# Graph attention joined with a selective state-space scan and feed-forward layer

A Trainium2 kernel in raw Bass, and a series of changes to it. Each change is traced through the code, then its result is given.

A first block gathers node rows for each pair of edge tiles, normalises them with `bn_stats` and `bn_aggr`, and scatter-adds attention sums into the DRAM table `agg`. A second block walks chunks of 512 nodes, and in each period chunk c+1 is prepared ("pre"), chunk c is scanned over 16 states ("scan") and chunk c-1 is finished ("post"). Buffers such as `X`, `DT` and `DTX` have a ring of three slots, chosen by `rings(r)`. Each engine runs its own stream, and order between instructions comes mostly from `Steps`: every listed name adds one to a semaphore when its instruction is done, and a wait for a name in chunk c asks for `(c + AHEAD) * len(self.names) + self.place[name]`. The counts hold only while each name is signalled once per chunk, in the listed order.

## The inputs

The reference program's inputs, by name, type and shape:

~~~text
x: float32 [50000, 256]
src: int32 [12500]
dst: int32 [12500]
edge_weight: float32 [12500]
node_vec: float32 [50000]
L0_gnn_gat_w: float32 [256, 256]
L0_gnn_gat_a_src: float32 [4, 64]
L0_gnn_gat_a_tgt: float32 [4, 64]
L0_gnn_gat_b: float32 [256]
L0_gnn_ln_local_g: float32 [256]
L0_gnn_ln_local_b: float32 [256]
L0_gnn_ln_global_g: float32 [256]
L0_gnn_ln_global_b: float32 [256]
L0_gnn_ln2_g: float32 [256]
L0_gnn_ln2_b: float32 [256]
L0_gnn_in_proj_w: float32 [512, 256]
L0_gnn_conv_w: float32 [256, 4]
L0_gnn_conv_b: float32 [256]
L0_gnn_x_proj_w: float32 [48, 256]
L0_gnn_dt_proj_w: float32 [256, 16]
L0_gnn_dt_proj_b: float32 [256]
L0_gnn_A_log: float32 [256, 16]
L0_gnn_D_param: float32 [256]
L0_gnn_out_proj_w: float32 [256, 256]
L0_gnn_wl: float32 [256, 256]
L0_gnn_wg: float32 [256, 256]
L0_gnn_ff1_w: float32 [512, 256]
L0_gnn_ff1_b: float32 [512]
L0_gnn_ff2_w: float32 [256, 512]
L0_gnn_ff2_b: float32 [256]
~~~

## The kernel

This version passes the check below. Parts that the changes do not touch are left out, as marked.

~~~python
from contextlib import ExitStack
import concourse.bass as bass
from concourse import mybir
ALU = mybir.AluOpType
ACT = mybir.ActivationFunctionType
AX_X = mybir.AxisListType.X
F32 = mybir.dt.float32
BF16 = mybir.dt.bfloat16
I32 = mybir.dt.int32
RMAX = bass.bass_isa.ReduceOp.max
P = 128
D = 256
HALVES = D // P
NH, FOUT = 4, 64
AW = D + NH
NS = 16
RANK = 16
TAPS = 4
CH = 512
SUB = CH // P
PLACES = P * CH
FF = 2 * D
EPS = 1e-5
BIG = 3.4028234e38
FAR = -3.0e38
LN_MAX = 1e18
SMALL = 1 / 256
AHEAD = 3
class Steps:
    def __init__(self, sem, names):
        self.sem, self.names = sem, names.split()
        self.place = {name: i + 1 for i, name in enumerate(self.names)}
    def start(self, eng):
        eng.sem_inc(self.sem, AHEAD * len(self.names))
    def at(self, c, name):
        return (c + AHEAD) * len(self.names) + self.place[name]
    def wait(self, eng, c, name):
        eng.wait_ge(self.sem, self.at(c, name))
    def done(self, ins, name):
        assert name in self.place
        ins.then_inc(self.sem, 1)
def build(nc, a, out):
    N = a["x"].shape[0]
    E = a["src"].shape[0]
    NC = -(-N // CH)
    ET = -(-E // P)
    ET += ET % 2
    NPAD = -(-(N + P) // P) * P
    assert N < PLACES and NC >= 5 and (NC - 2) % 3 == 0
    agg = nc.dram_tensor("agg_table", (NPAD, AW), F32, kind="Internal").ap()
    with ExitStack() as ctx:
        ctx.enter_context(nc.allow_non_contiguous_dma(reason="vectors by channel, a few hundred words each"))
        def sb(name, shape, dt=F32, c=ctx):
            return c.enter_context(nc.sbuf_tensor(name, shape, dt))
        def sem(name):
            return ctx.enter_context(nc.semaphore(name))
        s_alone = sem("s_alone")
        def alone(eng):
            eng.sem_inc(s_alone, 1)
        ident = sb("ident", [P, P])
        eps_c = sb("eps_c", [P, 1])
        one_c = sb("one_c", [P, 1])
        mhalf_c = sb("mhalf_c", [P, 1])
        ones_row = sb("ones_row", [1, P])
        in_w = sb("in_w", [P, HALVES, 2 * D])
        xp_w = sb("xp_w", [P, HALVES, 2 * NS + RANK])
        dt_w = sb("dt_w", [2 * NS + RANK, D])
        out_w = sb("out_w", [P, HALVES, D])
        wl_w = sb("wl_w", [P, HALVES, D])
# ... lines 70 to 73 left out
        LLG, LLB, LGG, LGB, DTB, DPR, CVB = range(7)
# ... lines 75 to 83 left out
        with p1:
            def s1(name, shape, dt=F32):
                return sb(name, shape, dt, p1)
            gat_wT = s1("gat_wT", [P, HALVES, D])
# ... lines 88 to 127 left out
            KI = s1("KI", [P, 2, 2, CH])
# ... lines 129 to 136 left out
            ps_deg = p1.enter_context(nc.psum_tensor("ps_deg", [P, CH], F32))
            ps_T = [p1.enter_context(nc.psum_tensor(f"ps_T{i}", [P, CH], F32)) for i in range(2)]
            ps_M = [p1.enter_context(nc.psum_tensor(f"ps_M{i}", [P, CH], F32)) for i in range(2)]
            ps_S = [p1.enter_context(nc.psum_tensor(f"ps_S{i}", [P, CH], F32)) for i in range(2)]
# ... lines 141 to 166 left out
            def whole(tile):
                return tile[tuple([slice(None)] * len(tile.shape))]
            def by_half(ap):
                return ap.rearrange("(k p) n -> p k n", p=P)
# ... lines 171 to 179 left out
            N_LOADS = len(weight_loads) + len(col_loads) + len(row_loads) + 2 + 2 * NH
# ... lines 181 to 190 left out
            KEY_BITS, ROW_BITS = 16, 9
            plan, cur, dve_ops, stages, turns = [], 0, 0, 0, 0
            def add(kind, k, dist, ops):
                nonlocal cur, dve_ops, stages, turns
                plan.append(dict(kind=kind, k=k, dist=dist, cur=cur, begin=dve_ops, end=dve_ops + ops,
                                 stages=stages, turns=turns))
                dve_ops += ops
                if kind == "stage":
                    stages += 1
                if kind == "turn":
                    turns += 1
                if kind != "sign":
                    cur = 1 - cur
# ... lines 204 to 217 left out
            def _(sp):
                sp.wait_ge(s_const, C_DST)
                for tile, name in ((src_i, "src"), (dst_i, "dst")):
                    if full_e:
                        sp.dma_start(tile[0:full_e, :], a[name][0:full_e * ET].rearrange("(p t) -> p t", t=ET))\
                          .then_inc(s_edges, 16)
                    if rest_e:
                        sp.dma_start(tile[full_e:full_e + 1, 0:rest_e],
                                     a[name][full_e * ET:E].rearrange("(p t) -> p t", p=1)).then_inc(s_edges, 16)
                sp.wait_ge(s_const, C_ABLK)
                for h in range(NH):
                    rows_h = slice(h * FOUT % P, h * FOUT % P + FOUT)
                    for j, name in enumerate(("gat_a_src", "gat_a_tgt")):
                        sp.dma_start(a_blk[rows_h, h * FOUT // P, j, h:h + 1],
                                     a[name][h, :].rearrange("(f o) -> f o", o=1)).then_inc(s_weights, 16)
                sp.wait_ge(s_const, C_KEYS)
                sp.dma_start(KI[0:full_n, 0, 0, :], a["noise"][0:full_n * CH].rearrange("(p t) -> p t", t=CH))\
                  .then_inc(s_noise, 16)
                if rest_n:
                    sp.dma_start(KI[full_n:full_n + 1, 0, 0, 0:rest_n],
                                 a["noise"][full_n * CH:N].rearrange("(p t) -> p t", p=1)).then_inc(s_noise, 16)
                for i in range(0, table_len, zero_len):
                    m = min(zero_len, table_len - i)
                    sp.dma_start(table[:, i:i + m], zeros[:, 0:m]).then_inc(s_table, 16)
                sp.wait_ge(s_table, 16 * table_dmas)
            @block.gpsimd
            def _(pool):
                ea_pool.start(pool)
                nc.gpsimd.memset(eps_c[:, :], EPS).then_inc(s_const, 1)
                nc.gpsimd.memset(ones_row[:, :], 1.0).then_inc(s_const, 1)
                nc.gpsimd.iota(iota_row[:, :], [[1, CH]], base=0, channel_multiplier=0,
                               allow_small_or_imprecise_dtypes=True).then_inc(s_const, 1)
                nc.gpsimd.iota(dump_f[:, :], [[1, 1]], base=N, channel_multiplier=1,
                               allow_small_or_imprecise_dtypes=True).then_inc(s_const, 1)
                nc.gpsimd.iota(part_i[:, :], [[1, ET]], base=0, channel_multiplier=ET).then_inc(s_const, 1)
                nc.gpsimd.memset(src_i[:, :], PLACES - 1).then_inc(s_const, 1)
                nc.gpsimd.memset(dst_i[:, :], N).then_inc(s_const, 1)
                nc.gpsimd.memset(zeros[:, :], 0.0).then_inc(s_const, 1)
                nc.gpsimd.memset(zeros_b[:, :], 0.0).then_inc(s_const, 1)
                nc.gpsimd.memset(a_blk[:, :, :, :], 0.0).then_inc(s_const, 1)
                nc.gpsimd.memset(KI[:, 0, 0, :], BIG).then_inc(s_const, 1)
                nc.gpsimd.iota(KI[:, 0, 1, :], [[1, CH]], base=0, channel_multiplier=CH,
                               allow_small_or_imprecise_dtypes=True).then_inc(s_const, 1)
                nc.gpsimd.iota(pl_i[:, :], [[1, CH]], base=0, channel_multiplier=CH).then_inc(s_const, 1)
                nc.gpsimd.memset(ident[:, :], 0.0)
                nc.gpsimd.memset(low_tri[:, :], 1.0)
                nc.gpsimd.memset(xe[:, :, :, :], 0.0)
                nc.gpsimd.memset(sel[:, :, :], 0.0).then_inc(s_const, 1)
                pool.wait_ge(s_const, C_MEM)
                nc.gpsimd.affine_select(out=ident[:, :], in_=ident[:, :], compare_op=ALU.not_equal, fill=1.0,
                                        base=0, pattern=[[-1, P]], channel_multiplier=1).then_inc(s_const, 1)
                nc.gpsimd.affine_select(out=low_tri[:, :], in_=low_tri[:, :], compare_op=ALU.is_gt, fill=0.0,
                                        base=0, pattern=[[-1, P]], channel_multiplier=1).then_inc(s_const, 1)
                for part in range(3):
                    pool.wait_ge(s_const, C_TRI + part)
                    nc.gpsimd.affine_select(out=sel[:, :, :], in_=sel[:, :, :], compare_op=ALU.not_equal, fill=1.0,
                                            base=-2 * NS * part, pattern=[[-1, 2 * NS], [0, P]],
                                            channel_multiplier=1).then_inc(s_const, 1)
                pool.wait_ge(s_edges, 16 * edge_dmas)
                with pool.Fori(0, ET // 2) as i:
                    ea_act.wait(pool, i - 1, "relu1")
                    ea_dve.wait(pool, i - 1, "stats")
                    nc.gpsimd.tensor_copy(ecur[:, :, 0], src_i[:, bass.ds(i * 2, 2)])
                    ea_pool.done(nc.gpsimd.tensor_copy(ecur[:, :, 1], dst_i[:, bass.ds(i * 2, 2)]), "idx")
                    ea_pool.wait(pool, i, "idx")
                    alone(pool)
                    for b in range(2):
                        for j in range(2):
                            nc.gpsimd.indirect_dma_start(
                                xe[:, b, j, :], None, a["x"], bass.IndirectOffsetOnAxis(ecur[:, b, j:j + 1], 0),
                                bounds_check=N - 1, oob_is_err=False).then_inc(s_gath, 16)
                pool.wait_ge(s_max, 4)
                nc.gpsimd.partition_all_reduce(emax[:, 1:2], emax[:, 0:1], P, RMAX).then_inc(s_max, 1)
                pool.wait_ge(s_table, 16 * table_dmas)
                with pool.Fori(0, ET // 2) as i:
                    for b in range(2):
                        eb_act.wait(pool, i, f"sum{b}")
                        eb_dve.wait(pool, i, "idx")
                        pool.wait_ge(s_scat[1 - b], (i + b) * 16)
                        alone(pool)
                        nc.gpsimd.indirect_dma_start(
                            agg, bass.IndirectOffsetOnAxis(eidx[:, b:b + 1], 0), esum[:, b, :], None,
                            bounds_check=NPAD - 1, oob_is_err=True, compute_op=ALU.add).then_inc(s_scat[b], 16)
                for b in range(2):
                    pool.wait_ge(s_scat[b], 16 * (ET // 2))
            @block.scalar
            def _(act):
                nc.scalar.preload_act_table_set("natural_log_exp_and_others")
                ea_act.start(act)
                eb_act.start(act)
                for tile, source in weight_loads:
                    act.dma_start(whole(tile), source).then_inc(s_weights, 16)
                act.dma_start(dt_w[2 * NS:2 * NS + RANK, :], a["dt_projT"]).then_inc(s_weights, 16)
                act.dma_start(ff1_b[:, :], a["ff1_b"].rearrange("(k p) -> p k", p=P)).then_inc(s_weights, 16)
# ... lines 312 to 324 left out
                nc.scalar.copy(row_bc[:, 2, :], ps_S[1][:, 0:D]).then_inc(s_prep_act, 1)
                act.wait_ge(s_const, C_EPS)
                with act.Fori(0, ET // 2) as i:
                    ea_dve.wait(act, i, "aggr")
                    ea_act.done(nc.scalar.activation(ers[:, :], emv[:, :, 1], ACT.Ln, bias=eps_c[:, :]), "ln")
                    ea_act.wait(act, i, "ln")
                    ea_act.done(nc.scalar.activation(ers[:, :], ers[:, :], ACT.Exp, scale=-0.5), "rstd")
                    ea_dve.wait(act, i, "nmr")
                    for b in range(2):
                        ea_pe.wait(act, i - 1, f"T{b}")
# ... lines 335 to 349 left out
                act.wait_ge(s_max, 6)
                nc.scalar.activation(eexp[:, :, :], elog[:, :, :], ACT.Exp, bias=emax[:, 2:3]).then_inc(s_max, 1)
                with act.Fori(0, ET // 2) as i:
                    for b in range(2):
# ... lines 354 to 437 left out
            def _(dve):
                ea_dve.start(dve)
                eb_dve.start(dve)
                dve.wait_ge(s_edges, 16 * edge_dmas)
                dve.wait_ge(s_const, C_SEL)
                nc.vector.tensor_single_scalar(eidx_hi[:, :], src_i[:, :], 9, ALU.logical_shift_right)
                nc.vector.tensor_single_scalar(eidx_lo[:, :], src_i[:, :], CH - 1, ALU.bitwise_and)
# ... lines 445 to 451 left out
                with dve.Fori(0, ET // 2) as i:
                    dve.wait_ge(s_gath, (i + 1) * 64)
                    ea_act.wait(dve, i - 1, "ln")
                    for q in range(4):
                        last = nc.vector.bn_stats(est[:, q, :], xe[:, q // 2, q % 2, :])
                    ea_dve.done(last, "stats")
                    ea_dve.wait(dve, i, "stats")
                    alone(dve)
                    for q in range(4):
                        last = nc.vector.bn_aggr(emv[:, q, :], est[:, q, :])
                    ea_dve.done(last, "aggr")
                    ea_act.wait(dve, i, "rstd")
                    ea_act.wait(dve, i - 1, "relu1")
                    ea_dve.done(nc.vector.scalar_tensor_tensor(enm[:, :], emv[:, :, 0], -1.0, ers[:, :], ALU.mult,
# ... lines 466 to 516 left out
                def step(ins):
                    nonlocal ops
                    ops += 1
                    ins.then_inc(s_sort, 1)
# ... lines 521 to 552 left out
                        def sides(ap):
                            v = ap.rearrange("p x (g two d) -> p x g two d", two=2, d=d)
                            return v[:, :, :, 0, :], v[:, :, :, 1, :]
                        def half(ap):
                            return ap.rearrange("p (g d) -> p g d", d=d)
# ... lines 558 to 575 left out
        NRING = 3
        X = sb("X", [P, NRING, SUB, D])
        H0 = sb("H0", [P, NRING, SUB, D])
        idx = sb("idx", [P, NRING, SUB], I32)
        XS = sb("XS", [P, NRING, 2 * HALVES, CH])
        DT = sb("DT", [P, NRING, HALVES, CH])
        DTX = sb("DTX", [P, NRING, HALVES, CH])
        BC3 = sb("BC3", [3 * 2 * NS, NRING, CH], BF16)
        H0T = sb("H0T", [P, HALVES, CH])
        XCP = sb("XCP", [P, HALVES, TAPS - 1 + CH])
        AZ = sb("AZ", [P, 2 * HALVES, CH])
        EX = sb("EX", [P, 2 * HALVES, CH])
        R1 = sb("R1", [2 * NS, CH])
        MID = sb("MID", [2 * NS, CH], BF16)
        DTR = sb("DTR", [2 * NS + RANK, CH])
# ... lines 591 to 594 left out
        BS = sb("BS", [P, 2, CH])
        DB = sb("DB", [P, 2, HALVES, CH])
        HS = sb("HS", [P, 2, HALVES, CH])
        GS = sb("GS", [P, 2, HALVES, CH])
        last_h = sb("last_h", [P, NS, HALVES])
        AG = sb("AG", [P, SUB, AW])
        XB = sb("XB", [P, SUB, D])
        F1 = sb("F1", [P, FF // P, CH])
        YV = F1[:, 0:HALVES, :]
        HG = F1[:, HALVES:, :].rearrange("p h (u n) -> p (h u) n", n=D)
        RS = sb("RS", [P, SUB, D])
        DIFF = RS[:, :, :].rearrange("p (h u) n -> p h (u n)", h=HALVES)
        LV = sb("LV", [P, SUB, D])
        OUT = LV
        LM = sb("LM", [P, SUB, D])
        GT = LM[:, :, :].rearrange("p (h u) n -> p h (u n)", h=HALVES)
        HAT = sb("HAT", [P, HALVES, CH])
        HLT = sb("HLT", [P, HALVES, CH])
# ... lines 613 to 617 left out
        PSY = ctx.enter_context(nc.psum_tensor("PSY", [P, HALVES, CH], F32))
        PSA = ctx.enter_context(nc.psum_tensor("PSA", [P, HALVES, CH], F32))
        PSB = ctx.enter_context(nc.psum_tensor("PSB", [P, CH], F32))
        PSC = ctx.enter_context(nc.psum_tensor("PSC", [P, CH], F32))
        PSW = [ctx.enter_context(nc.psum_tensor(f"PSW{i}", [P, CH], F32)) for i in range(2)]
        s_x = sem("s_x")
        s_ag = sem("s_ag")
        s_out = sem("s_out")
        s_main = sem("s_main")
        r_pool = Steps(sem("r_pool"), "idx tu series")
        r_act = Steps(sem("r_act"), "ln rstd relu h0T0 h0T1 in0 in1 in2 in3 e lnp sig dtr abs0 rel0 abs1 rel1 u w sq t L")
        r_dve = Steps(sem("r_dve"), "stats aggr nmr carry c0 c1 c2 c3 guard silu hi r1 mid mids lo corr lsum small pick dt dtx")
        r_pe = Steps(sem("r_pe"), "h0T0 h0T1 in0 in1 in2 in3 dbc dt0 dt1")
        DVE_B = [n for n in range(NS) if n % 4 == 2]
        POOL_B = [n for n in range(NS) if n not in DVE_B]
        def states(*names, of=range(NS)):
            return " ".join(f"{x}{n}" for n in of for x in names)
        c_pe_b = Steps(sem("c_pe_b"), states("B"))
# ... lines 636 to 647 left out
        PRE, POST = "pre", "post"
# ... lines 649 to 662 left out
        def bank(section, what):
            return [u[1:3] for u in uses].index((section, what)) % 2
        block = ctx.enter_context(nc.Block())
        def periods(eng, slot):
            def period(c, r, pre, scan, post):
                for n in range(NS):
                    slot(c, r, n, pre, scan, post)
            period(-1, NRING - 1, True, False, False)
            period(0, 0, True, True, False)
            with eng.Fori(0, (NC - 2) // 3) as i:
                for j in range(3):
                    period(i * 3 + (1 + j), (1 + j) % NRING, True, True, True)
            period(NC - 1, (NC - 1) % NRING, False, True, True)
            period(NC, NC % NRING, False, False, True)
        def rings(r):
            return (r + 1) % NRING, r, (r - 1) % NRING
        def back(c, n, k):
            return (c, n - k) if n >= k else (c - 1, n - k + NS)
        def wait_db(eng, c, n):
            (c_db_dve if n in DVE_B else c_db_pool).wait(eng, c, f"db{n}")
        def leads(n, pre, scan):
            return (scan and n < NS - 1) or (pre and n == NS - 1)
        def after(c, n, rp, rs):
            return (c, n + 1, rs) if n < NS - 1 else (c + 1, 0, rp)
        @block.gpsimd
        def _(pool):
            for st in (r_pool, o_pool):
                st.start(pool)
            c_db_pool.start(pool)
            nc.gpsimd.memset(one_c[:, :], 1.0)
            nc.gpsimd.memset(mhalf_c[:, :], -0.5)
            nc.gpsimd.memset(last_h[:, :, :], 0.0)
            nc.gpsimd.memset(XCP[:, :, :], 0.0)
            nc.gpsimd.memset(X[:, :, :, :], 0.0)
            nc.gpsimd.memset(AG[:, :, :], 0.0).then_inc(s_main, 1)
            pool.wait_ge(s_main, 1)
            def gather(dst, table, r, s, bound):
                return nc.gpsimd.indirect_dma_start(dst, None, table, bass.IndirectOffsetOnAxis(idx[:, r, s:s + 1], 0),
                                                    bounds_check=bound, oob_is_err=False)
            def slot(c, r, n, pre, scan, post):
                rp, rs, ro = rings(r)
                if leads(n, pre, scan):
                    c1, n1, r1 = after(c, n, rp, rs)
                    if n1 in POOL_B:
                        if n1 == 0:
                            r_dve.wait(pool, c1, "dtx")
                        c_act_b.wait(pool, c1, f"B{n1}")
                        cb, nb = back(c1, n1, 2)
                        c_dve.wait(pool, cb, f"s1_{nb}")
                        alone(pool)
                        c_db_pool.done(nc.gpsimd.tensor_tensor(
                            DB[:, n1 % 2, :, :], DTX[:, r1, :, :],
                            BS[:, n1 % 2, :].unsqueeze(1).broadcast_to([P, HALVES, CH]), ALU.mult), f"db{n1}")
                if n == 0 and pre:
                    o_dve.wait(pool, c - 2, "fo")
                    o_pool.wait(pool, c - 2, "xb")
                    if post:
                        pool.wait_ge(s_out, (c - 1) * (16 * SUB))
                    r_pool.done(nc.gpsimd.tensor_copy(idx[:, rp, :].rearrange("p (s o) -> p s o", o=1),
                                                      perm[:, :, bass.ds(c + 1, 1)]), "idx")
                    r_pool.wait(pool, c + 1, "idx")
                    alone(pool)
                    for s in range(SUB):
                        gather(X[:, rp, s, :], a["x"], rp, s, N - 1).then_inc(s_x, 16)
                if n == 1 and post:
                    o_dve.wait(pool, c - 2, "loc")
                    alone(pool)
                    for s in range(SUB):
                        gather(AG[:, s, :], agg, ro, s, N - 1).then_inc(s_ag, 16)
                if n == 2 and post:
                    o_dve.wait(pool, c - 2, "locs")
                    alone(pool)
                    o_pool.done(nc.gpsimd.tensor_tensor(HG[:, :, :], H0[:, ro, :, :],
# ... lines 736 to 742 left out
                                                        ALU.add), "xb")
                if n == 7 and post:
                    o_act.wait(pool, c - 1, "hLT1")
                    o_dve.wait(pool, c - 2, "gm")
                    alone(pool)
                    o_pool.done(nc.gpsimd.tensor_tensor(DIFF[:, :, :], HLT[:, :, :], HAT[:, :, :], ALU.subtract), "diff")
                if n == 11 and pre:
                    r_act.wait(pool, c + 1, "t")
                    alone(pool)
                    r_pool.done(nc.gpsimd.tensor_tensor(DT[:, rp, :, :], DT[:, rp, :, :], DTX[:, rp, :, :], ALU.mult), "tu")
                    r_pool.wait(pool, c + 1, "tu")
                    alone(pool)
                    r_pool.done(nc.gpsimd.tensor_tensor(DT[:, rp, :, :], DT[:, rp, :, :], EX[:, 0:2, :], ALU.add), "series")
                if n == NS - 1 and post:
                    o_dve.wait(pool, c - 1, "fo")
                    alone(pool)
                    for s in range(SUB):
                        nc.gpsimd.indirect_dma_start(
                            out, bass.IndirectOffsetOnAxis(idx[:, ro, s:s + 1], 0), OUT[:, s, :], None,
                            bounds_check=N - 1, oob_is_err=False).then_inc(s_out, 16)
            periods(pool, slot)
            pool.wait_ge(s_out, NC * SUB * 16)
        @block.scalar
        def _(act):
            nc.scalar.preload_act_table_set("natural_log_exp_and_others")
            for st in (r_act, c_act_b, c_act_a, o_act):
                st.start(act)
            def slot(c, r, n, pre, scan, post):
                rp, rs, ro = rings(r)
                cp, co = c + 1, c - 1
                if scan:
                    for h in range(HALVES):
                        cb, nb = back(c, n, 1)
                        c_dve.wait(act, cb, f"s{h}_{nb}")
                        if n == 0 and h == 0:
                            r_dve.wait(act, c, "dt")
                        c_act_a.done(nc.scalar.activation(PSA[:, h, :], DT[:, rs, h, :], ACT.Exp,
                                                          scale=a_neg[:, h, n:n + 1]), f"a{h}_{n}")
                if leads(n, pre, scan):
                    c1, n1, _ = after(c, n, rp, rs)
                    if n1 in POOL_B:
                        c_pe_b.wait(act, c1, f"B{n1}")
                        wait_db(act, *back(c1, n1, 2))
                        if n1 - 2 in DVE_B:
                            wait_db(act, *back(c1, n1, 4))
                        c_act_b.done(nc.scalar.copy(BS[:, n1 % 2, :], PSB[:, :]), f"B{n1}")
                if post:
# ... lines 790 to 841 left out
                if pre:
# ... lines 843 to 860 left out
                    if n == 4:
                        for h in range(HALVES):
                            r_pe.wait(act, cp, f"in{h}")
                            r_dve.wait(act, cp, "carry")
                            r_act.done(nc.scalar.copy(XCP[:, h, TAPS - 1:], PSW[bank(PRE, f"in{h}")][:, :]), f"in{h}")
                    if n == 5:
                        for h in range(2, 2 + HALVES):
                            r_pe.wait(act, cp, f"in{h}")
                            r_dve.wait(act, c, "dt")
                            r_act.done(nc.scalar.copy(AZ[:, h, :], PSW[bank(PRE, f"in{h}")][:, :]), f"in{h}")
                    if n == 7:
                        r_dve.wait(act, cp, "c3")
                        r_act.wait(act, cp, "in3")
                        r_act.done(nc.scalar.activation(EX[:, :, :], AZ[:, :, :], ACT.Exp, scale=-1.0), "e")
                        r_dve.wait(act, cp, "guard")
                        r_act.done(nc.scalar.activation(EX[:, :, :], EX[:, :, :], ACT.Ln, bias=1.0), "lnp")
                    if n == 8:
                        r_act.wait(act, cp, "lnp")
                        r_act.done(nc.scalar.activation(EX[:, :, :], EX[:, :, :], ACT.Exp, scale=-1.0), "sig")
                    if n == 9:
# ... lines 881 to 883 left out
                    if n == 10:
                        for h in range(HALVES):
                            r_pe.wait(act, cp, f"dt{h}")
                            if h == 0:
                                r_dve.wait(act, cp, "silu")
                            w = PSW[bank(PRE, f"dt{h}")][:, :]
                            r_act.done(nc.scalar.activation(EX[:, h, :], w, ACT.Abs, bias=cols[:, DTB, h:h + 1]),
                                       f"abs{h}")
                            r_act.done(nc.scalar.activation(EX[:, 2 + h, :], w, ACT.Relu, bias=cols[:, DTB, h:h + 1]),
                                       f"rel{h}")
                        r_act.wait(act, cp, "abs1")
                        r_act.done(nc.scalar.activation(EX[:, 0:2, :], EX[:, 0:2, :], ACT.Exp, scale=-1.0), "u")
                        r_act.wait(act, cp, "u")
                        r_act.done(nc.scalar.activation(AZ[:, 2:4, :], EX[:, 0:2, :], ACT.Identity, bias=one_c[:, :]), "w")
                        r_act.done(nc.scalar.activation(DTX[:, rp, :, :], EX[:, 0:2, :], ACT.Square), "sq")
                        r_act.done(nc.scalar.activation(DT[:, rp, :, :], EX[:, 0:2, :], ACT.Identity, scale=1.0 / 3,
                                                        bias=mhalf_c[:, :]), "t")
                        r_act.done(nc.scalar.activation(AZ[:, 0:2, :], EX[:, 0:2, :], ACT.Ln, bias=1.0), "L")
            periods(act, slot)
        @block.tensor
        def _(pe):
            for st in (r_pe, c_pe_b, c_pe_c, c_pe_y, o_pe):
                st.start(pe)
            def broadcast(ps, r, row):
                return nc.tensor.matmul(ps[:, :], sel[:, row, :], BC3[:, r, :], start=True, stop=True)
            def sum_y(c, n):
                c_dve.wait(pe, c, f"g{n}")
                if n == 0:
                    o_dve.wait(pe, c - 1, "y2")
                for h in range(HALVES):
                    last = nc.tensor.matmul(PSY[:, h, :], ident[:, :], GS[:, n % 2, h, :], start=(n == 0),
                                            stop=(n == NS - 1))
                c_pe_y.done(last, f"y{n}")
            def free_bank(u, c, pre, scan, post):
                kinds = {PRE: 1, POST: -1}
                for v in range(u - 2, -1, -2):
                    if (pre if uses[v][1] == PRE else post):
                        uses[v][3].wait(pe, c + kinds[uses[v][1]], uses[v][4])
                        return
                same_bank = [v for v in range(len(uses)) if v % 2 == u % 2]
                for v in reversed(same_bank):
                    if uses[v][1] == POST or scan or pre:
                        uses[v][3].wait(pe, c - 1 + kinds[uses[v][1]], uses[v][4])
                        return
            def slot(c, r, n, pre, scan, post):
                rp, rs, ro = rings(r)
                cp, co = c + 1, c - 1
                if leads(n, pre, scan):
# ... lines 932 to 937 left out
                    if n1 == 0:
                        r_dve.wait(pe, c1, "lo")
                    c_pe_b.done(broadcast(PSB, r1, n1), f"B{n1}")
                if scan:
# ... lines 942 to 948 left out
                for u, (at, section, what, _, _) in enumerate(uses):
# ... lines 950 to 994 left out
                    if what.startswith("h0T"):
                        r_act.wait(pe, cp, "relu")
                        for s in range(SUB):
                            last = nc.tensor.transpose(w[:, s * P:(s + 1) * P], H0[:, rp, s, h * P:(h + 1) * P],
                                                       ident[:, :])
                        r_pe.done(last, what)
                    if what.startswith("in"):
                        r_act.wait(pe, cp, "h0T1")
                        for k in range(HALVES):
                            last = nc.tensor.matmul(w[:, :], in_w[:, k, h * P:(h + 1) * P], H0T[:, k, :],
                                                    start=(k == 0), stop=(k == HALVES - 1))
                        r_pe.done(last, what)
                    if what == "dbc":
                        r_dve.wait(pe, cp, "silu")
                        for k in range(HALVES):
                            last = nc.tensor.matmul(w[0:2 * NS + RANK, :], xp_w[:, k, :], XS[:, rp, k, :],
                                                    start=(k == 0), stop=(k == HALVES - 1))
                        r_pe.done(last, what)
                    if what in ("dt0", "dt1"):
                        r_act.wait(pe, cp, "dtr")
                        r_pe.done(nc.tensor.matmul(w[:, :], dt_w[2 * NS:, h * P:(h + 1) * P], DTR[2 * NS:, :],
                                                   start=True, stop=True), what)
            periods(pe, slot)
        @block.vector
        def _(dve):
            for st in (r_dve, c_dve, c_db_dve, o_dve):
                st.start(dve)
            dve.wait_ge(s_main, 1)
            def stats(st, rows_of, tile_s, tile_m, c, names):
                for s in range(SUB):
                    last = nc.vector.bn_stats(tile_s[:, s, :], rows_of(s))
                st.done(last, names[0])
                st.wait(dve, c, names[0])
                alone(dve)
                for s in range(SUB):
                    last = nc.vector.bn_aggr(tile_m[:, s, :], tile_s[:, s, :])
                st.done(last, names[1])
            def slot(c, r, n, pre, scan, post):
                rp, rs, ro = rings(r)
                cp, co = c + 1, c - 1
# ... lines 1035 to 1055 left out
                if post:
# ... lines 1057 to 1120 left out
                    if n == 13:
                        banks = [PSW[bank(POST, f"ff2_{b}")][:, :].rearrange("p (s n) -> p s n", s=2) for b in range(2)]
                        for b in range(2):
                            o_pe.wait(dve, co, f"ff2_{b}")
                            for s in range(2):
                                last = nc.vector.bn_stats(st_o[:, 2 * b + s, :], banks[b][:, s, :])
                            o_dve.done(last, f"st2{'ab'[b]}")
                        o_dve.wait(dve, co, "st2b")
                        alone(dve)
                        for s in range(SUB):
                            last = nc.vector.bn_aggr(mv_o[:, s, :], st_o[:, s, :])
                        o_dve.done(last, "ag2")
                        o_act.wait(dve, co, "rs2")
                        o_dve.done(nc.vector.scalar_tensor_tensor(nm_o[:, :], mv_o[:, :, 0], -1.0, rs_o[:, :], ALU.mult,
                                                                  ALU.mult), "nm2")
# ... lines 1136 to 1148 left out
                if pre:
                    if n == 2:
                        dve.wait_ge(s_x, (cp + 1) * (16 * SUB))
                        stats(r_dve, lambda s: X[:, rp, s, :], st_p, mv_p, cp, ("stats", "aggr"))
                        r_act.wait(dve, cp, "rstd")
                        r_dve.done(nc.vector.scalar_tensor_tensor(nm_p[:, :], mv_p[:, :, 0], -1.0, rs_p[:, :], ALU.mult,
                                                                  ALU.mult), "nmr")
                    if n == 3:
                        r_dve.wait(dve, c, "c3")
                        r_dve.done(nc.vector.tensor_copy(XCP[:, :, 0:TAPS - 1], XCP[:, :, CH:CH + TAPS - 1]), "carry")
                    if n == 6:
                        r_act.wait(dve, cp, "in1")
                        r_dve.wait(dve, c, "dt")
                        for h in range(HALVES):
                            last = nc.vector.tensor_scalar(AZ[:, h, :], XCP[:, h, TAPS - 1:], conv_w[:, h, TAPS - 1:TAPS],
                                                           cols[:, CVB, h:h + 1], ALU.mult, ALU.add)
                        r_dve.done(last, "c0")
                        for t in range(1, TAPS):
                            r_dve.wait(dve, cp, f"c{t - 1}")
# ... lines 1168 to 1175 left out
                    if n == 8:
                        r_act.wait(dve, cp, "sig")
                        r_dve.done(nc.vector.tensor_tensor(XS[:, rp, :, :], AZ[:, :, :], EX[:, :, :], ALU.mult), "silu")
                    if n == 9:
                        r_pe.wait(dve, cp, "dbc")
                        w = PSW[bank(PRE, "dbc")][0:2 * NS, :]
                        r_dve.done(nc.vector.tensor_copy(BC3[0:2 * NS, rp, :], w), "hi")
                        r_dve.wait(dve, cp, "hi")
                        r_act.wait(dve, cp, "dtr")
                        r_dve.done(nc.vector.tensor_tensor(R1[:, :], w, BC3[0:2 * NS, rp, :], ALU.subtract), "r1")
                        r_dve.wait(dve, cp, "r1")
                        r_dve.done(nc.vector.tensor_copy(MID[:, :], R1[:, :]), "mid")
                        r_dve.wait(dve, cp, "mid")
                        r_dve.done(nc.vector.tensor_copy(BC3[2 * NS:4 * NS, rp, :], MID[:, :]), "mids")
                        r_dve.done(nc.vector.tensor_tensor(BC3[4 * NS:6 * NS, rp, :], R1[:, :], MID[:, :], ALU.subtract),
                                   "lo")
                    if n == 11:
                        r_act.wait(dve, cp, "w")
                        r_dve.done(nc.vector.scalar_tensor_tensor(AZ[:, 2:4, :], AZ[:, 2:4, :], -1.0, EX[:, 0:2, :],
                                                                  ALU.add, ALU.subtract), "corr")
                    if n == 12:
                        r_act.wait(dve, cp, "L")
                        r_dve.wait(dve, cp, "corr")
                        r_dve.done(nc.vector.tensor_tensor(AZ[:, 2:4, :], AZ[:, 0:2, :], AZ[:, 2:4, :], ALU.subtract),
                                   "lsum")
                    if n == 13:
                        r_pool.wait(dve, cp, "series")
                        r_dve.wait(dve, cp, "lsum")
                        r_dve.done(nc.vector.tensor_scalar(EX[:, 0:2, :], EX[:, 0:2, :], SMALL, None, ALU.is_lt), "small")
                        r_dve.wait(dve, cp, "small")
                        alone(dve)
                        r_dve.done(nc.vector.copy_predicated(AZ[:, 2:4, :], EX[:, 0:2, :].bitcast(I32), DT[:, rp, :, :]),
                                   "pick")
                    if n == 14:
                        r_dve.wait(dve, cp, "pick")
                        r_dve.done(nc.vector.tensor_tensor(DT[:, rp, :, :], AZ[:, 2:4, :], EX[:, 2:4, :], ALU.add), "dt")
                        r_dve.wait(dve, cp, "dt")
                        r_dve.done(nc.vector.tensor_tensor(DTX[:, rp, :, :], DT[:, rp, :, :], XS[:, rp, 0:2, :], ALU.mult),
                                   "dtx")
            periods(dve, slot)
def kernel(**inputs):
# ... lines 1217 to 1234 left out
    aps = {k[3:]: nc.dram_tensor(k, v.shape, mybir.dt.from_np(v.dtype), kind="ExternalInput").ap()
           for k, v in arrays.items()}
    out = nc.dram_tensor("out_x", arrays["in_x"].shape, F32, kind="ExternalOutput").ap()
# ... lines 1238 to 1240 left out
~~~

## The check

Each version is built for the chip and then run in the instruction-level simulator with its race detector on. The run must end, and the outputs must be finite and agree with the reference within bounds. A version can fail by a data race (a PSUM bank conflict among them), a semaphore race, a deadlock, NaN or inf, wrong values, a read of memory that it has not written, or a refusal by the build. The simulator fills memory that was never written with NaN and refuses most reads of bytes that still belong to an earlier tile.

## Change 1, to the kernel above

~~~diff
--- before.py
+++ after.py
@@ -1191,6 +1191,7 @@
                                    "lo")
                     if n == 11:
                         r_act.wait(dve, cp, "w")
+                        r_dve.done(nc.vector.tensor_scalar(DTX[:, rp, :, :], EX[:, 0:2, :], SMALL, None, ALU.is_lt), "small")
                         r_dve.done(nc.vector.scalar_tensor_tensor(AZ[:, 2:4, :], AZ[:, 2:4, :], -1.0, EX[:, 0:2, :],
                                                                   ALU.add, ALU.subtract), "corr")
                     if n == 12:
@@ -1203,7 +1204,6 @@
                         r_dve.wait(dve, cp, "lsum")
                         r_dve.done(nc.vector.tensor_scalar(EX[:, 0:2, :], EX[:, 0:2, :], SMALL, None, ALU.is_lt), "small")
                         r_dve.wait(dve, cp, "small")
-                        alone(dve)
                         r_dve.done(nc.vector.copy_predicated(AZ[:, 2:4, :], EX[:, 0:2, :].bitcast(I32), DT[:, rp, :, :]),
                                    "pick")
                     if n == 14:
~~~

The change adds a vector comparison at n == 11 that writes DTX[:, rp] and signals "small" on r_dve, and drops alone(dve) ahead of copy_predicated. Two things are to be checked: whether r_dve receives exactly one increment per listed name, in listed order, each period, and whether DTX[:, rp] still holds the square from "sq" when the gpsimd "tu" product reads it.

`r_dve` lists 21 names, with "corr" at place 16 and "small" at place 18. The added line signals "small" at n == 11 ahead of "corr", and the old call at n == 13 remains. `done` checks no more than that the name is listed, so each pre period brings 22 increments, and the new one fills place 16. Waits from "corr" onward are then met one instruction early. That fault starts when the new comparison completes, so the comparison's own write comes before it.

`r_act` lists "w" at place 19, "sq" at 20 and "t" at 21. Square writes `DTX[:, rp, :, :]` and signals "sq". The vector engine passes `r_act.wait(dve, cp, "w")`, one count short of "sq", and then writes the same 2 × 512 elements per partition. Nothing holds the comparison until Square has finished. The gpsimd wait on "t" covers Square but not the comparison, so "tu" has no guarantee of the square. Two engines write one DTX slot unordered, which is a data race.

Verdict: it fails with a data race.

Result: the version failed with a data race.

~~~text
RaceCondition: Single-core race (core 0)
WRITE(DTX) without proper synchronization with prior op WRITE(DTX) which is Activation instruction #792, but this WRITE is only synchronized with Activation instructions through #791.
Prior Instruction I-4152 : ACT Activation out=[dt.float32@DTX_set:[[3072, 128], [1, 1024]]] in=[dt.float32@EX_set:[[2048, 128], [1, 1024]], 0, 1, 0] func=ActivationFunctionType.Square  update:S[r_act]++1
Current Instruction I-7571 : DVE TensorScalarPtr wait:S[r_act]>=85 out=[dt.float32@DTX_set:[[3072, 128], [1, 1024]]] in=[dt.float32@EX_set:[[2048, 128], [1, 1024]], 0.00390625] op0=AluOpType.is_lt reverse0=False op1=AluOpType.bypass reverse1=False apply_transpose=False is_tensor_scalar_addr=False is_scalar_tensor_tensor=False is_tensor_tensor_scan=False negate_second_output=False  update:S[r_dve]++1
~~~

## Change 2, to the kernel above

~~~diff
--- before.py
+++ after.py
@@ -895,7 +895,6 @@
                         r_act.done(nc.scalar.activation(EX[:, 0:2, :], EX[:, 0:2, :], ACT.Exp, scale=-1.0), "u")
                         r_act.wait(act, cp, "u")
                         r_act.done(nc.scalar.activation(AZ[:, 2:4, :], EX[:, 0:2, :], ACT.Identity, bias=one_c[:, :]), "w")
-                        r_act.done(nc.scalar.activation(DTX[:, rp, :, :], EX[:, 0:2, :], ACT.Square), "sq")
                         r_act.done(nc.scalar.activation(DT[:, rp, :, :], EX[:, 0:2, :], ACT.Identity, scale=1.0 / 3,
                                                         bias=mhalf_c[:, :]), "t")
                         r_act.done(nc.scalar.activation(AZ[:, 0:2, :], EX[:, 0:2, :], ACT.Ln, bias=1.0), "L")
@@ -1203,7 +1202,6 @@
                         r_dve.wait(dve, cp, "lsum")
                         r_dve.done(nc.vector.tensor_scalar(EX[:, 0:2, :], EX[:, 0:2, :], SMALL, None, ALU.is_lt), "small")
                         r_dve.wait(dve, cp, "small")
-                        alone(dve)
                         r_dve.done(nc.vector.copy_predicated(AZ[:, 2:4, :], EX[:, 0:2, :].bitcast(I32), DT[:, rp, :, :]),
                                    "pick")
                     if n == 14:
~~~

The change deletes the Square activation that wrote DTX[:, rp] and signalled "sq", and drops alone(dve) before copy_predicated. Two things are to be checked: whether DTX[:, rp] holds the square of EX[:, 0:2, :] when the gpsimd "tu" product reads it, and whether the increments of r_act in each period match the names in its Steps list, so that every wait names the right instruction.

The deleted Square was the line that put u squared into `DTX[:, rp, :, :]`, and "tu" at n == 11 still multiplies by that slot. In period -1, `rings(2)` gives rp = 0. The printed write that remains is "dtx" at n == 14, behind the vector wait on "series", and "series" itself waits for "tu". DTX is allocated after `with p1:` has closed, so the first "tu" reads slot 0 with at most first-phase bytes in it. The simulator refuses a read of bytes that still belong to a first-phase tile. A chip would find no square there either.

`r_act` lists 22 names and now receives 21. From the starting 66, "w" brings 85, "t" 86 and "L" 87. The gpsimd wait for "t" asks for 66 + 21 = 87 and is met when "L" completes, so "tu" does run. The vector wait for "L" at n == 12 asks for 88, which chunk 0 no longer supplies. That second fault stalls another engine and does not hold gpsimd ahead of "tu", so the read of DTX is met first.

Verdict: it reads memory that it has not written, or goes out of bounds.

Result: the version read memory that it had not written, or went out of bounds.

~~~text
RuntimeError: Attempt to read data for sbuf tensor DTX (id: 82) accessed memory that's potentially conflicting with
  - proj (line 54, 
~~~

## Change 3, to the kernel above

~~~diff
--- before.py
+++ after.py
@@ -302,7 +302,6 @@
                     pool.wait_ge(s_scat[b], 16 * (ET // 2))
             @block.scalar
             def _(act):
-                nc.scalar.preload_act_table_set("natural_log_exp_and_others")
                 ea_act.start(act)
                 eb_act.start(act)
                 for tile, source in weight_loads:
@@ -456,7 +455,6 @@
                         last = nc.vector.bn_stats(est[:, q, :], xe[:, q // 2, q % 2, :])
                     ea_dve.done(last, "stats")
                     ea_dve.wait(dve, i, "stats")
-                    alone(dve)
                     for q in range(4):
                         last = nc.vector.bn_aggr(emv[:, q, :], est[:, q, :])
                     ea_dve.done(last, "aggr")
~~~

The change removes preload_act_table_set from the first scalar block and alone(dve) between the "stats" wait and the bn_aggr loop of the edge pass. Two things are to be checked: whether a table set containing each function used is active before the first block's activations, such as Ln into ers, and whether every bn_aggr reads est only after all four bn_stats have completed.

The first scalar block applies `ACT.Ln` into `ers` and then `ACT.Exp` on it. The deleted `preload_act_table_set` call writes no buffer and carries no `then_inc`, so no wait counts it. The Trainium skill's page "ScalarE: Activation LUTs" states that a pass of the compiler back end puts a table load before every activation that needs one. The set holding Ln is therefore active when `ers` is written, and likewise for Exp, without the explicit call.

In the edge pass four `bn_stats` fill `est[:, 0]` to `est[:, 3]`, and `ea_dve.done(last, "stats")` attaches the increment to the fourth. `ea_dve.wait(dve, i, "stats")` remains ahead of the `bn_aggr` loop. The Trainium skill's page "VectorE: DVE Perf Modes" says that a semaphore, or one intervening vector instruction, removes the stale read between vector instructions. The fourth result has the semaphore, and the first three come from earlier `bn_stats` in the same engine's strict FIFO queue, so the wait covers them too. The deleted `alone(dve)` added 1 to `s_alone`, which changes no count of `ea_dve`.

Verdict: it passes the check.

Result: the version passed the check.
